# Two-layer graph network with routed mixture-of-experts feed-forward blocks

A Trainium2 kernel in Tile, and a series of changes to it. Each change is traced through the code, then its result is given.

The kernel runs a graph layer, a 64-expert top-6 feed-forward layer, a second graph layer and an 8-expert top-1 feed-forward layer over 1024 tokens. `moe` is a software pipeline over units: each trip of `for u in range(NU + 3)` handles `gate_up(u)`, `yout(u - 2)` and `scatter(u - 2)`, while `gather(u + lead)` fetches token rows ahead of use. In the final layer units 0 to 7 are shared-expert blocks and units 8 to 15 are the eight experts; `hook(u)` calls `g1_route(xc, NT + u)`, which finishes routing while the shared units run. TensorE multiplies split fp16 weights into eight PSUM banks, VectorE and ScalarE evacuate them, and GpSimd issues the indirect gathers and scatters. Tile derives the semaphores from the order in which the code traces reads and writes, and gives each tag its `bufs` slots.

## The inputs

The reference program's inputs, by name, type and shape:

~~~text
x: float32 [1024, 512]
src: int32 [16384]
dst: int32 [16384]
L0_gnn_W: float32 [512, 512]
L0_gnn_b: float32 [512]
L0_gnn_diffusion_weights: float32 [4]
L0_ffn_router_w: float32 [64, 512]
L0_ffn_bias: float32 [64]
L0_ffn_shared_w_gate: float32 [2, 256, 512]
L0_ffn_shared_w_up: float32 [2, 256, 512]
L0_ffn_shared_w_down: float32 [2, 512, 256]
L0_ffn_w_gate: float32 [64, 256, 512]
L0_ffn_w_up: float32 [64, 256, 512]
L0_ffn_w_down: float32 [64, 512, 256]
L1_gnn_wc: float32 [512, 512]
L1_gnn_wn: float32 [512, 512]
L1_gnn_bias: float32 [512]
L1_ffn_gate_w: float32 [8, 512]
L1_ffn_w1: float32 [8, 256, 512]
L1_ffn_w2: float32 [8, 512, 256]
L1_ffn_w3: float32 [8, 256, 512]
L1_ffn_sw1: float32 [256, 512]
L1_ffn_sw2: float32 [512, 256]
~~~

## The kernel

This version passes the check below. Parts that the changes do not touch are left out, as marked.

~~~python
import math
from contextlib import ExitStack
import numpy as np
import concourse.bass as bass
import concourse.tile as tile
from concourse import mybir
from concourse.masks import make_identity
F32 = mybir.dt.float32
F16 = mybir.dt.float16
I32 = mybir.dt.int32
U32 = mybir.dt.uint32
AF = mybir.ActivationFunctionType
ALU = mybir.AluOpType
AX = mybir.AxisListType
PSUM = bass.MemoryType.PSUM
DRAM = bass.MemoryType.DRAM
P = 128
NTOK = 1024
D = 512
NT = 8
NE = 64
F = 256
CAP = 192
TOPK = 6
NEDGE = 16384
WB = 32
NB = NTOK // WB
WT = 5
XS = 16.0
WS = 64.0
PS = XS * WS
CS = 64.0
WF = (4, 3, 3)
WQ = (3, 3, 4)
def bc(ap, shape):
    return ap.broadcast_to(shape)
class Kern:
    def __init__(self, tc, A, es, dbg=None):
        self.tc, self.nc, self.A, self.es, self.dbg = tc, tc.nc, A, es, dbg or {}
    def T(self, lbl, i):
        if "rec" in self.dbg:
            self.dbg["rec"].append((lbl, i.ins.name))
        return i
    def pool(self, name, bufs=1, **kw):
        return self.es.enter_context(self.tc.tile_pool(name=name, bufs=bufs, **kw))
    def setup(self):
# ... lines 47 to 51 left out
        for i in range(8):
            t = pp.tile([P, 512], F32, name=f"bank{i}")
# ... lines 54 to 56 left out
        self.id16 = cp.tile([P, P], F16, name="id16")
        make_identity(nc, self.id16)
        self.id32 = cp.tile([P, P], F32, name="id32")
        make_identity(nc, self.id32)
        self.iota = cp.tile([P, 256], F16, name="iota")
        nc.gpsimd.iota(self.iota, pattern=[[1, 256]], base=0, channel_multiplier=0,
                       allow_small_or_imprecise_dtypes=True)
        self.ones = cp.tile([P, P], F16, name="ones")
        nc.vector.memset(self.ones, 1.0)
        self.mhalf = cp.tile([P, 1], F32, name="mhalf")
        nc.vector.memset(self.mhalf, -0.5)
    def ln_stats(self, x):
        nc, sp = self.nc, self.sp
        st = sp.tile([P, 6], F32, name="ln_st")
        nc.vector.bn_stats(st, x)
        mv = sp.tile([P, 2], F32, name="ln_mv")
        nc.vector.bn_aggr(mv, st)
        ve = sp.tile([P, 1], F32, name="ln_ve")
        nc.vector.tensor_scalar(ve, mv[:, 1:2], 1e-5, None, ALU.add)
        rs = sp.tile([P, 1], F32, name="ln_rs")
        nc.gpsimd.tensor_tensor(rs, ve, self.mhalf, ALU.pow)
        nb = sp.tile([P, 1], F32, name="ln_nb")
        nc.vector.scalar_tensor_tensor(nb, mv[:, 0:1], -1.0, rs, ALU.mult, ALU.mult)
        return rs, nb
    def ln_norm(self, out, x):
        rs, nb = self.ln_stats(x)
        self.nc.scalar.activation(out, x, AF.Identity, bias=nb, scale=rs)
# ... lines 84 to 92 left out
    def split_w(self, wh, wl, w):
        nc = self.nc
        nc.scalar.activation(wh, w, AF.Copy, scale=WS)
        nc.vector.scalar_tensor_tensor(wl, w, WS, wh, ALU.mult, ALU.subtract)
    def bias_row(self, pool, name, ap):
        nc = self.nc
        n = ap.shape[-1]
        b = pool.tile([1, n], F32, name=name)
        nc.sync.dma_start(b, ap)
        bh = pool.tile([1, n], F16, name=name + "h")
        bl = pool.tile([1, n], F16, name=name + "l")
# ... lines 104 to 106 left out
    def bias_mm(self, out, b):
        nc = self.nc
        nc.tensor.matmul(out, self.ones[0:1, :], b[0], start=True, stop=False)
        nc.tensor.matmul(out, self.ones[0:1, :], b[1], start=False, stop=False)
    def mm3(self, out, lh, ll, rh, rl, start, stop):
        nc = self.nc
        nc.tensor.matmul(out, lh, rh, start=start, stop=False)
        nc.tensor.matmul(out, lh, rl, start=False, stop=False)
        nc.tensor.matmul(out, ll, rh, start=False, stop=stop)
    def edges(self, gp, C):
        nc, A, tc = self.nc, self.A, self.tc
        ed = A["edges"]
        NJ = NEDGE // P
        e0 = gp.tile([P, NJ, 2], I32, name="e0")
        nc.sync.dma_start(e0, ed[:NEDGE, :].rearrange("(p t) c -> p t c", p=P))
        self.e0 = e0
        df = gp.tile([P, NJ], F16, name="df")
        nc.vector.tensor_copy(df, e0[:, :, 1])
        blk0 = gp.tile([P, NB, NJ], F16, name="blk0")
# ... lines 126 to 129 left out
        self.ioS = gp.tile([P, P, 2 * WT], F16, name="ioS")
        nc.gpsimd.iota(self.ioS, pattern=[[1, P], [0, 2 * WT]], base=0, channel_multiplier=0,
                       allow_small_or_imprecise_dtypes=True)
        self.ioV = gp.tile([P, 256, WT], F16, name="ioV")
        nc.gpsimd.iota(self.ioV, pattern=[[1, 256], [0, WT]], base=0, channel_multiplier=0,
                       allow_small_or_imprecise_dtypes=True)
        blkn = gp.tile([P, NB], F32, name="blkn")
        nc.gpsimd.iota(blkn, pattern=[[1, NB]], base=0, channel_multiplier=0,
                       allow_small_or_imprecise_dtypes=True)
        cmp = gp.tile([P, NB, NJ], F16, name="cmp")
# ... lines 140 to 146 left out
        st_f = gp.tile([P, NB], F32, name="st_f")
        nc.vector.tensor_reduce(st_f, st_ps.rearrange("p (b j) -> p b j", b=NB), AX.X, ALU.add)
        st_i = gp.tile([P, NB], I32, name="st_i")
        nc.vector.tensor_copy(st_i, st_f)
        win = gp.tile([P, NB, WT, 2], I32, name="win")
        lo = gp.tile([P, NB, WT], F16, name="lo")
        vv = gp.tile([P, NB, WT], F16, name="vv")
        bad = gp.tile([P, NB, WT], F32, name="bad")
        Cv = C.rearrange("p h (b d) -> p b h d", d=WB)
        GB = 4
        for g in range(NB // GB):
# ... lines 158 to 164 left out
            for b in range(g * GB, g * GB + GB, 2):
                bank = self.bk[2 + (b // 2) % 3]
                S = gp.tile([P, P, 2 * WT], F16, name="ohS", bufs=2)
# ... lines 168 to 170 left out
                for h in range(2):
                    V = gp.tile([P, 256, WT], F16, name="ohV", bufs=3)
# ... lines 173 to 177 left out
        tot = gp.tile([P, 1], F32, name="tot")
        nc.vector.tensor_reduce(tot, bad.rearrange("p a b -> p (a b)"), AX.X, ALU.add)
        toth = gp.tile([P, 1], F16, name="toth")
        nc.vector.tensor_copy(toth, tot)
        nc.tensor.matmul(self.bk[1][:, 0:1], self.ones, toth, start=True, stop=True)
        flag = self.cp.tile([P, 1], I32, name="flag")
        nc.vector.tensor_scalar(flag, self.bk[1][:, 0:1], float(NB * WT * P - NEDGE), None, ALU.subtract)
        return flag
    def codes(self, gp, src, dst, lo, vv, bad, blk, shape):
        nc = self.nc
        t = [gp.tile(shape, I32, name=f"code{k}") for k in range(5)]
# ... lines 189 to 212 left out
    def edges_general(self, gp, C, flag):
        nc, tc = self.nc, self.tc
        NJ = NEDGE // P
        self.resid = self.dp.tile([P, NT, NTOK], F16, name="resid")
        with tc.If(nc.values_load(flag[0:1, 0:1], min_val=0, max_val=NEDGE) > 0):
            cd = self.dp.tile([P, NT, NTOK], F16, name="cd")
            src, dst = self.e0[:, :, 0], self.e0[:, :, 1]
            t = [gp.tile([P, NJ], I32, name=f"gc{k}") for k in range(5)]
            lo = gp.tile([P, NJ], F32, name="glo")
# ... lines 222 to 227 left out
            blk = gp.tile([P, 1], F32, name="gblk")
            nc.vector.memset(blk, 0.0)
            bad = gp.tile([P, NJ], F32, name="gbad")
            vv = gp.tile([P, NJ], F32, name="gvv")
            with tc.For_i(0, NTOK, WB) as b0:
                nc.vector.tensor_tensor(bad, t[4], bc(blk, [P, NJ]), ALU.not_equal)
                nc.vector.scalar_tensor_tensor(vv, bad, 1024.0, t[3], ALU.mult, ALU.add)
                for j in range(NJ):
                    S = gp.tile([P, P], F16, name="gS", bufs=2)
                    nc.vector.tensor_scalar(S, self.iota[:, :P], lo[:, j:j + 1], None, ALU.is_equal)
                    V = gp.tile([P, 256], F16, name="gV", bufs=2)
# ... lines 239 to 241 left out
                ct = gp.tile([P, NT, WB], F16, name="gct")
                nc.vector.tensor_copy(ct, ps)
                rt = gp.tile([P, NT, WB], F16, name="grt")
# ... lines 245 to 247 left out
                rr = gp.tile([P, NT], F32, name="grr")
# ... lines 249 to 252 left out
    def gnn0(self, xc, prefetch, x1_done):
        nc, A, tc = self.nc, self.A, self.tc
        with ExitStack() as left:
            ga = left.enter_context(tc.tile_pool(name="g0a", bufs=1))
            ch, cl = [ga.tile([P, NT, D], F16, name="ch0")], [ga.tile([P, NT, D], F16, name="cl0")]
            acc = ga.tile([P, NT, D], F32, name="acc")
            rs = ga.tile([P, NT, 2], F32, name="rs")
            dw = ga.tile([P, 4], F32, name="dw")
            nc.sync.dma_start(dw, A["dw"].partition_broadcast(P))
            w0 = ga.tile([P, 1], F32, name="w0")
            nc.vector.tensor_scalar(w0, dw[:, 0:1], 1.0 / PS, None, ALU.mult)
            with tc.tile_pool(name="cnt", bufs=1, side="right") as cp:
                C = cp.tile([P, NT, NTOK], F16, name="C")
                with tc.tile_pool(name="edge", bufs=1, side="right") as ep:
                    self.flag = self.edges(ep, C)
                    W = ep.tile([P, 4, D], F32, name="W")
                    nc.scalar.dma_start(W, A["W0"].rearrange("(c p) n -> p c n", p=P))
                    Wh = ep.tile([P, 4, D], F16, name="Wh")
                    Wl = ep.tile([P, 4, D], F16, name="Wl")
                    self.split_w(Wh, Wl, W)
                    bias = self.bias_row(ep, "b0", A["b0"])
                    for i in range(NT):
                        xn = ep.tile([P, D], F32, name="xn", bufs=2)
                        xTh = ep.tile([P, 4, P], F16, name="xTh", bufs=2)
                        xTl = ep.tile([P, 4, P], F16, name="xTl", bufs=2)
# ... lines 278 to 286 left out
                gb = left.enter_context(tc.tile_pool(name="g0b", bufs=1))
                B = gb.tile([P, NT, NTOK], F16, name="B")
                self.CT = cp.tile([P, NT, NTOK], F16, name="CT")
# ... lines 290 to 292 left out
            r1 = ga.tile([P, NT], F32, name="r1")
            nc.vector.tensor_tensor(r1, rs[:, :, 0], rs[:, :, 1], ALU.add)
            rinv = ga.tile([P, NT], F32, name="rinv")
            nc.vector.tensor_scalar(r1, r1, 1.0, 1.0, ALU.add, ALU.max)
            nc.vector.reciprocal(rinv, r1)
            wr = ga.tile([P, 3, NT], F32, name="wr")
# ... lines 299 to 314 left out
            with tc.tile_pool(name="g0c", bufs=1) as gc:
                ch.append(gc.tile([P, NT, D], F16, name="ch1"))
                cl.append(gc.tile([P, NT, D], F16, name="cl1"))
# ... lines 318 to 320 left out
            rp = self.rp.enter_context(tc.tile_pool(name="route", bufs=1, side="right"))
# ... lines 322 to 324 left out
    def moe_persist(self, mp):
        self.nE = mp.tile([1, NE], I32, name="nE")
        self.idg = mp.tile([P, 2, NE], I32, name="idg")
        self.ids = mp.tile([P, 2, NE], I32, name="ids")
        self.G = mp.tile([P, 2, NE], F32, name="G")
        self.moe_consts(mp)
    def moe_setup(self, mp):
        nc, A = self.nc, self.A
        self.xs = self.dp.tile([NTOK, 2 * D], F16, name="xs")
        rw = mp.tile([P, 4, NE], F32, name="rw")
        nc.scalar.dma_start(rw, A["router"].rearrange("(c p) n -> p c n", p=P))
        self.rwh = mp.tile([P, 4, NE], F16, name="rwh")
        self.rwl = mp.tile([P, 4, NE], F16, name="rwl")
        self.split_w(self.rwh, self.rwl, rw)
        self.rb = self.bias_row(mp, "rb", A["rbias"])
        self.ioE = mp.tile([P, NE, TOPK], F16, name="ioE")
        nc.gpsimd.iota(self.ioE, pattern=[[1, NE], [0, TOPK]], base=0, channel_multiplier=0,
                       allow_small_or_imprecise_dtypes=True)
        self.ioC = mp.tile([P, CAP, TOPK], F16, name="ioC")
        nc.gpsimd.iota(self.ioC, pattern=[[1, CAP], [0, TOPK]], base=0, channel_multiplier=0,
                       allow_small_or_imprecise_dtypes=True)
        self.eq = mp.tile([P, NT, NE, TOPK], F16, name="eq")
    def moe_consts(self, mp):
        nc = self.nc
        self.tri = mp.tile([P, P], F16, name="tri")
# ... lines 350 to 352 left out
        self.tid = mp.tile([P, NT], F32, name="tid")
        nc.gpsimd.iota(self.tid, pattern=[[P, NT]], base=1, channel_multiplier=1,
                       allow_small_or_imprecise_dtypes=True)
        self.dump = mp.tile([P, 2], F32, name="dump")
        nc.gpsimd.iota(self.dump, pattern=[[P, 2]], base=NTOK + 1, channel_multiplier=1,
                       allow_small_or_imprecise_dtypes=True)
    def ln_scaled(self, x):
        nc, sp = self.nc, self.sp
        st = sp.tile([P, 6], F32, name="ln_st")
        nc.vector.bn_stats(st, x)
        mv = sp.tile([P, 2], F32, name="ln_mv")
        nc.vector.bn_aggr(mv, st)
        ve = sp.tile([P, 1], F32, name="ln_ve")
        nc.vector.tensor_scalar(ve, mv[:, 1:2], 1e-5, 1.0 / (XS * XS), ALU.add, ALU.mult)
        rs = sp.tile([P, 1], F32, name="ln_rs")
        nc.gpsimd.tensor_tensor(rs, ve, self.mhalf, ALU.pow)
        nb = sp.tile([P, 1], F32, name="ln_nb")
        nc.vector.scalar_tensor_tensor(nb, mv[:, 0:1], -1.0, rs, ALU.mult, ALU.mult)
        return rs, nb
    def ln_rows(self, x, xr, scr, stats=None):
        nc = self.nc
        rs, nb = stats or self.ln_scaled(x)
        nc.scalar.activation(xr[:, :D], x, AF.Identity, bias=nb, scale=rs)
        nc.scalar.activation(scr, x, AF.Identity, bias=nb, scale=rs)
        nc.gpsimd.tensor_tensor(xr[:, D:], scr, xr[:, :D], ALU.subtract)
    def route(self, rp, x, i):
        nc, sp = self.nc, self.sp
        ts = slice(i * P, (i + 1) * P)
        xr = rp.tile([P, 2 * D], F16, name="xr", bufs=2)
        scr = rp.tile([P, D], F32, name="scr", bufs=2)
# ... lines 383 to 393 left out
        m8 = sp.tile([P, 8], F32, name="m8")
        nc.vector.max(m8, lg)
        nm = sp.tile([P, 1], F32, name="nm")
        nc.vector.tensor_scalar(nm, m8[:, 0:1], -1.0 / PS, None, ALU.mult)
        ex = sp.tile([P, NE], F32, name="ex", bufs=2)
        zs = sp.tile([P, 1], F32, name="zs")
        nc.scalar.activation(ex, lg, AF.Exp, bias=nm, scale=1.0 / PS, accum_out=zs)
        e8 = sp.tile([P, 8], F32, name="e8")
        nc.vector.max(e8, ex)
        i8 = sp.tile([P, 8], U32, name="i8")
        nc.vector.max_index(i8, e8, ex)
        idf = sp.tile([P, TOPK], F16, name="idf")
# ... lines 406 to 413 left out
        rz = sp.tile([P, 1], F32, name="rz")
        nc.vector.reciprocal(rz, zs)
        p6 = sp.tile([P, TOPK], F32, name="p6")
        ps = sp.tile([P, 1], F32, name="ps")
        nc.vector.tensor_scalar(p6, e8[:, :TOPK], rz, 1e-9, ALU.mult, ALU.add, accum_out=ps)
        rg = sp.tile([P, 1], F32, name="rg")
        nc.vector.reciprocal(rg, ps)
        g6 = sp.tile([P, TOPK], F32, name="g6")
        nc.vector.tensor_scalar(g6, p6, rg, 1024.0, ALU.mult, ALU.mult)
        gh = sp.tile([P, TOPK], F16, name="gh")
        nc.vector.tensor_copy(gh, g6)
        gl = sp.tile([P, TOPK], F16, name="gl")
        nc.vector.tensor_tensor(gl, g6, gh, ALU.subtract)
        R = rp.tile([P, 3, NE, TOPK], F16, name="R", bufs=2)
# ... lines 428 to 430 left out
        t0 = rp.tile([P, NE, TOPK], F16, name="t0", bufs=2)
        nc.vector.tensor_tensor(t0, eq, bc(pre.unsqueeze(2), [P, NE, TOPK]), ALU.mult)
        sl = sp.tile([P, TOPK], F32, name="sl")
        nc.vector.tensor_reduce(sl, t0.rearrange("p e k -> p k e"), AX.X, ALU.add)
        slh = sp.tile([P, TOPK], F16, name="slh")
        nc.vector.tensor_copy(slh, sl)
        OS = rp.tile([P, CAP, TOPK], F16, name="OS", bufs=2)
# ... lines 438 to 447 left out
    def lists(self, rp):
# ... lines 449 to 455 left out
        for h in range(2):
# ... lines 457 to 459 left out
            z = rp.tile([P, NE], F32, name="z", bufs=2)
            nc.vector.tensor_scalar(z[:n], b[:, :NE], 0.0, self.dump[:n, h:h + 1], ALU.is_equal, ALU.mult)
            nc.vector.scalar_tensor_tensor(self.ids[:n, h], z[:n], -1.0, b[:, :NE], ALU.add, ALU.add)
            g = rp.tile([P, NE], F32, name="g", bufs=2)
# ... lines 464 to 466 left out
    def acc_init(self, pool):
        nc = self.nc
        self.acc = [self.dp.tile([NTOK + CAP, D], F32, name=f"acc{k}") for k in range(2)]
        zero = pool.tile([P, 2 * D], F32, name="wf0", bufs=WF[0])[:, :D]
# ... lines 471 to 476 left out
    def shared_early(self, ep, xc, todo):
        nc = self.nc
        for q, (s, i) in enumerate(todo):
# ... lines 480 to 484 left out
            sg = ep.tile([P, 2 * P], F32, name="sge")
            nc.scalar.activation(sg, bank[:, :2 * P], AF.Silu, scale=1.0 / PS)
            h32 = ep.tile([P, 2 * P], F32, name="h32e")
            nc.vector.scalar_tensor_tensor(h32, bank[:, 2 * P:], XS / PS, sg, ALU.mult, ALU.mult)
            hh = ep.tile([P, 2 * P], F16, name="hhe")
            nc.vector.tensor_copy(hh, h32)
            hl = ep.tile([P, 2 * P], F16, name="hle")
# ... lines 492 to 504 left out
    def wload(self, k):
# ... lines 506 to 513 left out
        wf = self.wp.tile([P, 1024], F32, name=f"wf{k}", bufs=WF[k])
        self.nc.sync.dma_start(wf, src)
        self.raw[key, k] = wf
    def wconv(self, key, k, dst=None):
        self.wconv_hi(key, k, dst)
        self.wconv_lo()
    def wconv_hi(self, key, k, dst=None):
        wh, wl = dst or [self.wq.tile([P, 1024], F16, name=f"w{h}{k}", bufs=WQ[k]) for h in "hl"]
        self.nc.scalar.activation(wh, self.raw[key, k], AF.Copy, scale=WS)
        self.W[key, k] = (wh, wl)
        self.low.append((key, k))
    def wconv_lo(self):
        for key, k in self.low:
            wh, wl = self.W[key, k]
            self.nc.vector.scalar_tensor_tensor(wl, self.raw.pop((key, k)), WS, wh, ALU.mult, ALU.subtract)
            self.wload(k)
        self.low = []
    def shared_conv(self, pool):
        for s in range(2):
            for k in range(3):
                self.wconv((0, NE + s), k, [pool.tile([P, 1024], F16, name=f"s{h}{s}{k}") for h in "hl"])
    def wcn_conv(self, q):
        d = [self.sh.tile([P, 1024], F16, name=f"s{h}0{q}") for h in "hl"]
        self.wconv(("wcn", q), q % 2, d)
    def wresume(self):
        held, self.hold, self.held = self.held, False, []
        for k in held:
            self.wload(k)
    def gu_mm(self, outs, w, xts, n):
        wh, wl = w
        for f in range(2):
            for c in range(4):
                s = slice(c * F + f * P, c * F + f * P + P)
                self.mm3(outs[f], wh[:, s], wl[:, s], xts[c], xts[4 + c], c == 0, c == 3)
    def down_mm(self, y, hh, hl, w):
        wh, wl = w
        for f in range(2):
            d = slice(f * D, f * D + D)
            self.nc.tensor.matmul(y, hh[f], wh[:, d], start=f == 0, stop=False)
            self.nc.tensor.matmul(y, hh[f], wl[:, d], start=False, stop=False)
            self.nc.tensor.matmul(y, hl[f], wh[:, d], start=False, stop=f == 1)
    def gather_tiles(self, pool):
        self.GL, self.xas, self.xbs = 4, [], []
        for n, l, m in ((P, self.xas, self.GL), (CAP - P, self.xbs, self.GL - 1)):
            for k in range(m):
                t = pool.tile([n, 2 * D], F16, name=f"x{n}_{k}", bufs=1)
                self.nc.vector.memset(t, 0.0)
                l.append(t)
    def moe(self, ep, xc, units, L):
        nc, tc = self.nc, self.tc
        final = "out" in L
        NU = len(units)
# ... lines 566 to 569 left out
        XG, XR, XT, SG, H, Y = {}, {}, {}, {}, {}, {}
        NV, NP, NA = {}, {}, {}
        ta, tb = self.bk[6].bitcast(F16), self.bk[7].bitcast(F16)
        def unit(u):
            return units[u] if 0 <= u < NU else (None, None)
        def expert(fn):
            def f(u, *a):
                kind, e = unit(u)
                if kind == "e":
                    fn(u, e, *a)
            return f
        def anyunit(fn):
            def f(u, *a):
                kind, e = unit(u)
                if kind:
                    fn(u, kind, e, *a)
            return f
# ... lines 587 to 589 left out
        def pieces(u):
            out = []
            while todo:
                t, e, k = todo[0]
                j = order.index(e) - WQ[k]
                free = j < 0 or when[order[j]] + k // 2 * 2 < u
                if t > u + 1 and (len(out) == 3 or not free):
                    break
                assert free
                out.append(((lay, e), k))
                todo.pop(0)
            while not todo and extra and len(out) < 3:
                key, k = extra[0]
                if key[0] == 1:
                    j = len(order) + key[1] - WQ[k]
                    if j >= len(order) or when[order[j]] + k // 2 * 2 >= u:
                        break
                out.append(extra.pop(0))
            return out
        @expert
        def count(u, e):
            NV[u] = nc.tensor.value_load(L["nE"][0:1, e:e + 1], min_val=0, max_val=NTOK)
        @expert
        def countp(u, e):
            NP[u] = nc.gpsimd.value_load(L["nE"][0:1, e:e + 1], min_val=0, max_val=NTOK)
        @expert
        def counta(u, e):
            NA[u] = nc.scalar.value_load(L["nE"][0:1, e:e + 1], min_val=0, max_val=NTOK)
# ... lines 618 to 626 left out
        ROWS = self.dbg.get("rows", ((32, 64, 96, P), (32, 64)))
        COLS = self.dbg.get("cols", (64, 96, P, 160, CAP))
        def rows(v, fa, fc):
            tiers(v, ROWS[0], fa)
            with tc.If(v > P):
                tiers(v, [P + n for n in ROWS[1]], lambda n: fc(n - P))
        @expert
        def gather(u, e):
            k, j = order.index(e) % GL, order.index(e) % (GL - 1)
            def one(t, h, n):
                self.T(("gath", u), nc.gpsimd.indirect_dma_start(
                    out=t[:n], out_offset=None, in_=L["xs"],
                    in_offset=bass.IndirectOffsetOnAxis(ap=L["idg"][:n, h, e:e + 1], axis=0)))
            rows(NP[u], lambda n: one(xas[k], 0, n), lambda n: one(xbs[j], 1, n))
            XG[u] = (xas[k], xbs[j])
        @expert
        def gatherx(u, e):
            if not final:
                return
            k = order.index(e) % 2
            def one(t, h, n):
                nc.gpsimd.indirect_dma_start(
                    out=t[:n], out_offset=None, in_=L["base"],
                    in_offset=bass.IndirectOffsetOnAxis(ap=L["idg"][:n, h, e:e + 1], axis=0))
            rows(NP[u], lambda n: one(xras[k], 0, n), lambda n: one(xrbs[k], 1, n))
            XR[u] = (xras[k], xrbs[k])
        @expert
        def trans(u, e):
            xa = XG[u][0]
            for q in range(8):
                self.T(("trans", u), nc.tensor.transpose(ta[:, q * P:(q + 1) * P], xa[:, q * P:(q + 1) * P], self.id16))
        @expert
        def transC(u, e):
            xb = XG[u][1]
            for q in range(8):
                nc.tensor.transpose(tb[:, q * 64:(q + 1) * 64], xb[:, q * P:(q + 1) * P], self.id16[:64, :64])
        @expert
        def evac(u, e):
            XT[u] = xts[order.index(e) % 2]
            self.T(("evac", u), nc.vector.tensor_copy(XT[u][:, :, :P], ta.rearrange("p (q n) -> p q n", q=8)))
        @expert
        def evacC(u, e):
            t = XT[u][:, :, P:]
            v = tb[:, :512].rearrange("p (q n) -> p q n", q=8)
            with tc.If(NA[u] > P) as c:
                nc.scalar.activation(t, v, AF.Copy)
            with c.Else():
                nc.scalar.activation(t[:, :, :1], v[:, :, :1], AF.Copy)
        @anyunit
        def gate_up(u, kind, e):
            banks = self.bk[2 * (u % 2):2 * (u % 2) + 2]
            if kind == "s":
                s, i = e
                x = [self.xT[:, q, i * P:(i + 1) * P] for q in range(8)]
                ws, m = ([W[("sw", 0), 2]] if final else [W[(0, NE + s), k] for k in range(2)]), P
            else:
                x = [XT[u][:, q] for q in range(8)]
                ws, m = [W.pop(((lay, e), k)) for k in range(2)], CAP
            def body(n):
                for b, w in zip(banks, ws):
                    self.gu_mm([b[:, f * m:f * m + n] for f in range(2)], w, [t[:, :n] for t in x], n)
            if kind == "s":
                body(P)
                return
            tiers(NV[u], COLS, body)
        @anyunit
        def silu(u, kind, e):
            bg = self.bk[2 * (u % 2)]
            n = 2 * CAP if kind == "e" else 2 * P
            sg = ep.tile([P, 2 * CAP], F32, name="sg")
            fn = AF.Gelu if final and kind == "s" else AF.Silu
            self.T(("silu", u), nc.scalar.activation(sg[:, :n], bg[:, :n], fn, scale=1.0 / PS))
            SG[u] = sg
        @anyunit
        def hprod(u, kind, e):
            bu = self.bk[2 * (u % 2) + 1]
            n = 2 * CAP if kind == "e" else 2 * P
            if final and kind == "s":
                sg = SG.pop(u)
                hh = ep.tile([P, 2 * CAP], F16, name="hh", bufs=3)
                nc.vector.tensor_scalar(hh[:, :n], sg[:, :n], XS, None, ALU.mult)
                hl = ep.tile([P, 2 * CAP], F16, name="hl", bufs=3)
                nc.vector.scalar_tensor_tensor(hl[:, :n], sg[:, :n], XS, hh[:, :n], ALU.mult, ALU.subtract)
                H[u] = (hh, hl)
                return
            h32 = ep.tile([P, 2 * CAP], F32, name="h32")
            self.T(("h32", u), nc.vector.scalar_tensor_tensor(h32[:, :n], bu[:, :n], XS / PS, SG.pop(u)[:, :n],
                                                              ALU.mult, ALU.mult))
            hh = ep.tile([P, 2 * CAP], F16, name="hh", bufs=3)
            nc.vector.tensor_copy(hh[:, :n], h32[:, :n])
            H[u] = (h32, hh)
        @anyunit
        def hlow(u, kind, e):
            if final and kind == "s":
                return
            h32, hh = H[u]
            n = 2 * CAP if kind == "e" else 2 * P
            hl = ep.tile([P, 2 * CAP], F16, name="hl", bufs=3)
            eng = nc.gpsimd if kind == "e" else nc.vector
            self.T(("hl", u), eng.tensor_tensor(hl[:, :n], h32[:, :n], hh[:, :n], ALU.subtract))
            H[u] = (hh, hl)
        @anyunit
        def down(u, kind, e):
            hh, hl = H[u]
            m = CAP if kind == "e" else P
            w = W[(lay, e), 2] if kind == "e" else W[("sw", 1), 2] if final else W[(0, NE + e[0]), 2]
            v = lambda t: [t[:, f * m:f * m + P] for f in range(2)]
            self.down_mm(self.bk[4], v(hh), v(hl), w)
        @expert
        def downC(u, e):
            hh, hl = H.pop(u)
            w = W.pop(((lay, e), 2))
            y = self.bk[5][:CAP - P]
            v = lambda t: [t[:, f * CAP + P:f * CAP + CAP] for f in range(2)]
            with tc.If(NV[u] > P) as c:
                self.down_mm(y, v(hh), v(hl), w)
            with c.Else():
                for f in range(6):
                    nc.tensor.matmul(y[:, :16], v(hh)[0], w[0][:, :16], start=f == 0, stop=f == 5)
        @anyunit
        def yout(u, kind, e):
            if kind == "s":
                i = e[1]
                sc = 1.0 if final else 0.5
                nc.vector.scalar_tensor_tensor(xc[:, i], self.bk[4], sc / PS, xc[:, i], ALU.mult, ALU.add)
                if final:
                    nc.sync.dma_start(L["base"][i * P:(i + 1) * P, :], xc[:, i])
                return
            ys = ep.tile([P, D], F32, name="ys0", bufs=3)
            if final:
                nc.vector.scalar_tensor_tensor(ys, self.bk[4], 1.0 / PS, XR[u][0], ALU.mult, ALU.add)
            else:
                self.T(("ys", u), nc.scalar.activation(ys, self.bk[4], AF.Copy, scale=L["G"][:, 0, e:e + 1]))
            Y[u] = ys
        @expert
        def youtC(u, e):
            ys = ycs[order.index(e) % 2]
            if final:
                nc.vector.scalar_tensor_tensor(ys, self.bk[5][:CAP - P], 1.0 / PS, XR[u][1], ALU.mult, ALU.add)
                Y[u] = (Y[u], ys)
                return
            g = L["G"][:CAP - P, 1, e:e + 1]
            with tc.If(NA[u] > P) as c:
                nc.scalar.activation(ys, self.bk[5][:CAP - P], AF.Copy, scale=g)
            with c.Else():
                nc.scalar.activation(ys[:, :1], self.bk[5][:CAP - P, :1], AF.Copy, scale=g)
            Y[u] = (Y[u], ys)
        @expert
        def scatter(u, e):
            k = order.index(e)
            def one(a, ys, h, n):
                off = bass.IndirectOffsetOnAxis(ap=L["ids"][:n, h, e:e + 1], axis=0)
                if final:
                    d = nc.gpsimd.indirect_dma_start(out=L["out"], out_offset=off, in_=ys[:n], in_offset=None,
                                                     bounds_check=NTOK - 1, oob_is_err=False)
                    tc.declare_no_dep(d.ins, group="rows", reason="every token's row is written once")
                    tc.add_to_no_dep_group("rows", d.ins)
                    return
                self.T(("scat", u), nc.gpsimd.indirect_dma_start(
                    out=self.acc[a % 2], out_offset=off, in_=ys[:n], in_offset=None, compute_op=ALU.add))
            ya, yc = Y.pop(u)
            def onec(n):
                one(k + 1, yc, 1, n)
            rows(NP[u], lambda n: one(k, ya, 0, n), onec)
        xts, ycs, xras, xrbs = [], [], [], []
        if final:
            for k in range(2):
                for n, l in ((P, xras), (CAP - P, xrbs)):
                    t = ep.tile([n, D], F32, name=f"r{n}_{k}", bufs=1)
                    nc.gpsimd.memset(t, 0.0)
                    l.append(t)
        for k in range(2):
            xts.append(ep.tile([P, 8, CAP], F16, name=f"xt{k}", bufs=1))
            ycs.append(ep.tile([CAP - P, D], F32, name=f"yc{k}", bufs=1))
        lead = L.get("lead", GL)
        hook, tail = L.get("hook", lambda u: None), L.get("tail", lambda u: None)
        for u in range(lead):
            countp(u)
            gather(u)
        count(0)
        counta(0)
# ... lines 808 to 813 left out
        for u in range(NU + 3):
# ... lines 815 to 821 left out
            evac(u + 1)
# ... lines 823 to 825 left out
            hook(u)
            todo_now = pieces(u)
            for k, (e, q) in enumerate(todo_now):
                if k == 2:
                    silu(u)
                if e[0] == "wcn":
                    self.wcn_conv(e[1])
                else:
                    self.wconv(e, q)
            if len(todo_now) < 3:
# ... lines 836 to 838 left out
            countp(u + lead)
            gather(u + lead)
# ... lines 841 to 843 left out
    def counts(self, gp):
# ... lines 845 to 850 left out
        ct = gp.tile([P, NT], F32, name="ct")
# ... lines 852 to 854 left out
    def gnn1_init(self, sc):
        self.sc = sc
        self.b1 = sc.tile([P, D], F32, name="b1")
        self.nc.sync.dma_start(self.b1, self.A["b1"].partition_broadcast(P))
        self.g1 = {}
    def g1_load(self, i):
        t = self.wp.tile([P, 2 * D], F32, name="wf2", bufs=WF[2])
        for q, a in enumerate(self.acc):
            self.nc.scalar.dma_start(t[:, q * D:q * D + D], a[i * P:(i + 1) * P, :])
        self.g1["a", i] = t
    def g1_x(self, xc, i):
        nc = self.nc
        x, t = xc[:, i], self.g1.pop(("a", i))
        (nc.vector if i < 2 else nc.gpsimd).tensor_tensor(x, x, t[:, :D], ALU.add)
        nc.vector.tensor_tensor(x, x, t[:, D:], ALU.add)
        xn = self.sc.tile([P, D], F32, name="scr", bufs=2)
        self.ln_norm(xn, x)
        self.g1["n", i] = xn
    def g1_t(self, i):
        xn, bank = self.g1.pop(("n", i)), self.bk[6 + i % 2]
        for c in range(4):
            self.nc.tensor.transpose(bank[:, c * P:(c + 1) * P], xn[:, c * P:(c + 1) * P], self.id32)
    def g1_split(self, i):
        nc = self.nc
        v = self.bk[6 + i % 2].rearrange("p (c n) -> p c n", c=4)
        xh, xl = [self.sc.tile([P, 4, P], F16, name=f"xT{h}1", bufs=2) for h in "hl"]
# ... lines 881 to 883 left out
    def g1_mm(self, xc, i):
        xh, xl = self.g1.pop(("x", i))
        for o, q in zip(self.bk[2 * (i % 2):], (0, 2)):
            for c in range(4):
                wh, wl = [w[:, c % 2 * D:c % 2 * D + D] for w in self.W[("wcn", q + c // 2), c // 2]]
                self.mm3(o, xh[:, c], xl[:, c], wh, wl, c == 0, c == 3)
        self.nc.gpsimd.tensor_tensor(xc[:, i], xc[:, i], self.b1, ALU.add)
    def g1_out(self, xc, i):
        nc = self.nc
        if i % 2 == 0:
            n = [f"s{h}1{i // 2}" if i < 6 else f"b{h}" for h in "hl"]
            p = self.sh if i < 6 else self.sc
            self.g1["b", i // 2] = [p.tile([P, 2 * D], F16, name=m) for m in n]
        al, be = self.bk[2 * (i % 2)], self.bk[2 * (i % 2) + 1]
        bh, bl = self.beta(i)
        nc.vector.scalar_tensor_tensor(xc[:, i], al, 1.0 / PS, xc[:, i], ALU.mult, ALU.add)
        nc.scalar.activation(bh, be, AF.Copy, scale=CS / PS)
        nc.vector.scalar_tensor_tensor(bl, be, CS / PS, bh, ALU.mult, ALU.subtract)
    def beta(self, j):
        return [t[:, j % 2 * D:j % 2 * D + D] for t in self.g1["b", j // 2]]
    def g1_step(self, xc, s):
        ok = lambda i: 0 <= i < NT
        if s == NT:
            t = self.sp.tile([P, 1], F32, name="gl1")
            self.nc.scalar.activation(t, self.mhalf, AF.Gelu)
        if s == -2:
            for i in range(3):
                self.g1_load(i)
        if ok(s + 1):
            self.g1_t(s + 1)
        if ok(s):
            self.g1_mm(xc, s)
        if ok(s - 1):
            self.g1_out(xc, s - 1)
        if ok(s + 1):
            self.g1_split(s + 1)
        if ok(s + 2):
            self.g1_x(xc, s + 2)
        if s > -2 and ok(s + 4):
            self.g1_load(s + 4)
    def gamma(self, xc, i, js):
        nc = self.nc
        ts = slice(i * P, (i + 1) * P)
        bank = self.bk[i % 3]
        for j in js:
            for q, b in enumerate(self.beta(j)):
                nc.tensor.matmul(bank, self.CT[:, j, ts], b, start=j + q == 0, stop=j + q == NT)
    def gamma_out(self, xc, i):
        self.nc.vector.scalar_tensor_tensor(xc[:, i], self.bk[i % 3], self.cinv[:, i:i + 1], xc[:, i],
                                            ALU.mult, ALU.add)
    def gnn1_resid(self, gp, xc):
        nc, tc = self.nc, self.tc
        with tc.If(nc.values_load(self.flag[0:1, 0:1], min_val=0, max_val=NEDGE) > 0):
            for i in range(NT):
                r = gp.tile([P, NTOK], F16, name="xr", bufs=2)
# ... lines 939 to 942 left out
                rT = gp.tile([P, NTOK], F16, name="xr", bufs=2)
# ... lines 944 to 949 left out
    def ffn1_setup(self, mp):
        nc, A = self.nc, self.A
        self.xs1 = self.dp.tile([NTOK, 2 * D], F16, name="xs1")
        self.base1 = self.dp.tile([NTOK, D], F32, name="base1")
        rw = mp.tile([P, 4, 8], F32, name="rw1")
        nc.sync.dma_start(rw, A["router1"].rearrange("(c p) n -> p c n", p=P))
        self.rw1 = (mp.tile([P, 4, 8], F16, name="rw1h"), mp.tile([P, 4, 8], F16, name="rw1l"))
        self.split_w(*self.rw1, rw)
        self.eq1 = mp.tile([P, NT, 8], F16, name="eq1")
        self.sl1 = mp.tile([P, NT], F32, name="sl1")
        self.R1 = mp.tile([P, NT, 8], F16, name="R1")
        self.nE1 = mp.tile([P, 8], I32, name="nE1")
        self.most1 = mp.tile([P, 1], I32, name="most1")
        self.idg1 = mp.tile([P, 2, 8], I32, name="idg1")
        self.ids1 = mp.tile([P, 2, 8], I32, name="ids1")
    def r1_norm(self, x, i, stats):
        xr = self.sc.tile([P, 2 * D], F16, name="xr", bufs=2)
        scr = self.sc.tile([P, D], F32, name="scr", bufs=2)
        self.ln_rows(x, xr, scr, stats)
        self.nc.sync.dma_start(self.xs1[i * P:(i + 1) * P, :], xr)
        self.g1["r", i] = xr
    def r1_trans(self, i):
        nc, xr, tb = self.nc, self.g1.pop(("r", i)), self.bk[4].bitcast(F16)
        for q in range(8):
            nc.tensor.transpose(tb[:, q * P:(q + 1) * P], xr[:, q * P:(q + 1) * P], self.id16)
        nc.scalar.activation(self.xT[:, :, i * P:(i + 1) * P], tb.rearrange("p (q n) -> p q n", q=8), AF.Copy)
    def r1_logits(self, i):
# ... lines 977 to 981 left out
        ls = sp.tile([P, 8], F32, name="ls")
        nc.vector.tensor_copy(ls, lg)
        m8 = sp.tile([P, 8], F32, name="m8")
        nc.vector.max(m8, ls)
        i8 = sp.tile([P, 8], U32, name="i8")
        nc.vector.max_index(i8, m8, ls)
        idf = sp.tile([P, 1], F32, name="idf1")
# ... lines 989 to 991 left out
    def r1_slots(self, i):
        nc, sp = self.nc, self.sp
        pre = self.bk[3][:, 8:16]
        for t in range(i + 1):
            nc.tensor.matmul(pre, self.tri if t == i else self.ones, self.eq1[:, t], start=(t == 0), stop=(t == i))
        t0 = sp.tile([P, 8], F32, name="t01")
        nc.vector.scalar_tensor_tensor(t0, pre, 1.0, self.eq1[:, i], ALU.mult, ALU.mult,
                                       accum_out=self.sl1[:, i:i + 1])
        OS = self.sc.tile([P, CAP], F16, name="OS1", bufs=2)
        nc.vector.tensor_scalar(OS, self.iota[:, :CAP], self.sl1[:, i:i + 1], None, ALU.is_equal)
        self.g1["s", i] = OS
        if i == NT - 1:
            cn = self.bk[3][:, 16:24]
            for t in range(NT):
                nc.tensor.matmul(cn, self.ones, self.eq1[:, t], start=(t == 0), stop=(t == NT - 1))
            nc.vector.tensor_copy(self.nE1, cn)
            mx = sp.tile([P, 1], F32, name="mx1")
            nc.vector.tensor_reduce(mx, cn, AX.X, ALU.max)
            nc.vector.tensor_copy(self.most1, mx)
    def r1_lists(self, i):
# ... lines 1012 to 1014 left out
        if i == NT - 1:
            for h, b in enumerate((self.bk[6][:, :8], self.bk[7][:CAP - P, :8])):
                self.list1(self.idg1[:, h], self.ids1[:, h], b, h)
    def g1_route(self, xc, g):
        ok = lambda i: 0 <= i < NT
        def stage(lag, f):
            for i in (g - lag, g - lag - 1):
                if ok(i) and (i == g - lag) == (i < NT - 1):
                    f(i)
        stage(5, self.r1_lists)
        stage(4, self.r1_slots)
        stage(3, self.r1_logits)
        if ok(g - 1):
            self.r1_norm(xc[:, g - 1], g - 1, self.g1.pop(("ln", g - 1)))
        self.wconv_lo()
        if ok(g):
            self.gamma(xc, g, range(NT // 2))
        stage(2, self.r1_trans)
        self.prefetch1()
        if ok(g):
            self.gamma(xc, g, range(NT // 2, NT))
            self.gamma_out(xc, g)
            self.g1["ln", g] = self.ln_scaled(xc[:, g])
    def list1(self, idg, ids, b, h):
        nc, sp, n = self.nc, self.sp, b.shape[0]
        nc.vector.tensor_scalar(idg[:n], b, 1.0, 0.0, ALU.subtract, ALU.max)
        z = sp.tile([P, 8], F32, name="z1")
        nc.vector.tensor_scalar(z[:n], b, 0.0, self.dump[:n, h:h + 1], ALU.is_equal, ALU.mult)
        nc.vector.scalar_tensor_tensor(ids[:n], z[:n], -1.0, b, ALU.add, ALU.add)
    def ffn1_prefetch(self, sw):
        todo = [("sw", q) for q in range(2)] + [((1, e), k) for e in range(max(WQ)) for k in range(3) if e < WQ[k]]
        def step(n=1):
            self.wconv_lo()
            for _ in range(min(n, len(todo))):
                key, k = todo.pop(0)
                if key == "sw":
                    self.wconv_hi((key, k), 2, [sw.tile([P, 1024], F16, name=f"sw{h}{k}") for h in "hl"])
                else:
                    self.wconv_hi(key, k)
        return step
    def ffn1_rest(self, rp):
        nc, tc, sp, L = self.nc, self.tc, self.sp, self.L1
        v = nc.values_load(self.most1[0:1, 0:1], min_val=0, max_val=NTOK)
        with tc.If(v > CAP):
            lo = rp.tile([P, 1], F32, name="lo1")
            nc.vector.memset(lo, float(CAP))
            with tc.For_i(0, 7, 1) as _:
                for i in range(NT):
                    s = sp.tile([P, 1], F32, name="sr")
                    nc.vector.tensor_tensor(s, self.sl1[:, i:i + 1], lo, ALU.subtract)
                    OS = rp.tile([P, P], F16, name="OSr", bufs=2)
                    nc.vector.tensor_scalar(OS, self.iota[:, :P], s, None, ALU.is_equal)
                    nc.tensor.matmul(self.bk[6][:, :8], OS, self.R1[:, i], start=i == 0, stop=i == NT - 1)
                idg = rp.tile([P, 8], I32, name="idgr")
                ids = rp.tile([P, 8], I32, name="idsr")
                self.list1(idg, ids, self.bk[6][:, :8], 0)
                for e in range(8):
                    w = []
                    for k in range(3):
                        wf = rp.tile([P, 1024], F32, name="wfr")
                        nc.sync.dma_start(wf, L["w"][e, :, k * 1024:k * 1024 + 1024])
                        wh = rp.tile([P, 1024], F16, name=f"whr{k}")
                        wl = rp.tile([P, 1024], F16, name=f"wlr{k}")
                        self.split_w(wh, wl, wf)
                        w.append((wh, wl))
                    xg = rp.tile([P, 2 * D], F16, name="xgr")
                    xb = rp.tile([P, D], F32, name="xbr")
                    for t, src in ((xg, L["xs"]), (xb, L["base"])):
                        nc.gpsimd.indirect_dma_start(out=t, out_offset=None, in_=src,
                                                     in_offset=bass.IndirectOffsetOnAxis(ap=idg[:, e:e + 1], axis=0))
                    tb = self.bk[4].bitcast(F16)
                    for q in range(8):
                        nc.tensor.transpose(tb[:, q * P:(q + 1) * P], xg[:, q * P:(q + 1) * P], self.id16)
                    xt = rp.tile([P, 8, P], F16, name="xtr")
# ... lines 1089 to 1091 left out
                    sg = rp.tile([P, 2 * P], F32, name="sgr")
                    nc.scalar.activation(sg, self.bk[0][:, :2 * P], AF.Silu, scale=1.0 / PS)
                    h32 = rp.tile([P, 2 * P], F32, name="h32r")
                    nc.vector.scalar_tensor_tensor(h32, self.bk[1][:, :2 * P], XS / PS, sg, ALU.mult, ALU.mult)
                    hh = rp.tile([P, 2 * P], F16, name="hhr")
                    hl = rp.tile([P, 2 * P], F16, name="hlr")
# ... lines 1098 to 1101 left out
                    ys = rp.tile([P, D], F32, name="ysr")
                    nc.vector.scalar_tensor_tensor(ys, self.bk[2], 1.0 / PS, xb, ALU.mult, ALU.add)
                    nc.gpsimd.indirect_dma_start(
                        out=L["out"], out_offset=bass.IndirectOffsetOnAxis(ap=ids[:, e:e + 1], axis=0), in_=ys,
                        in_offset=None, bounds_check=NTOK - 1, oob_is_err=False)
                nc.vector.tensor_scalar(lo, lo, float(P), None, ALU.add)
def build(tc, A, dbg=None):
    nc = tc.nc
    with ExitStack() as es:
        K = Kern(tc, A, es, dbg)
# ... lines 1112 to 1114 left out
        xc = main.tile([P, NT, D], F32, name="xc")
        for i in range(NT):
            nc.scalar.dma_start(xc[:, i], A["x"][i * P:(i + 1) * P, :])
        K.cres = main.tile([P, NT], F32, name="cres")
        nc.vector.memset(K.cres, 0.0)
        K.cinv = main.tile([P, NT], F32, name="cinv")
# ... lines 1121 to 1123 left out
        K.ctd = K.dp.tile([P, NT, NTOK], F16, name="ctd")
        shx = es.enter_context(ExitStack())
        K.rp = es.enter_context(ExitStack())
        def prefetch():
# ... lines 1128 to 1130 left out
            K.sh = shx.enter_context(tc.tile_pool(name="sh", bufs=1, side="right"))
            K.xT = K.sh.tile([P, 8, NTOK], F16, name="xT")
            K.shared_conv(K.sh)
            K.moe_setup(K.rp.enter_context(tc.tile_pool(name="rc", bufs=1, side="right")))
        K.gnn0(xc, prefetch, lambda rp, i: K.route(rp, xc[:, i], i))
        K.wq = K.pool("wq")
        L0 = dict(layer=0, nE=K.nE, idg=K.idg, ids=K.ids, G=K.G, xs=K.xs)
        for e, k in ((0, 0), (0, 1), (1, 0), (1, 1), (0, 2)):
            K.wconv((0, e), k)
        n0, n1, n2 = K.dbg.get("ns", (8, 4, 4))
        todo = [(0, i) for i in range(NT)] + [(1, i) for i in range(NT)]
        gx = es.enter_context(ExitStack())
        K.gather_tiles(gx.enter_context(tc.tile_pool(name="gx", bufs=1)))
        with tc.tile_pool(name="se", bufs=2) as se:
# ... lines 1145 to 1155 left out
        L0["extra"] = [(("wcn", q), q % 2) for q in range(4)]
        off = len(units) + K.dbg.get("off", 1)
        L0["tail"] = lambda u: K.g1_step(xc, u - off) if u - off >= -2 else None
        with tc.tile_pool(name="ep", bufs=2) as ep:
            K.moe(ep, xc, units, L0)
        x2p = K.pool("x2p")
        K.CT = K.sh.tile([P, NT, NTOK], F16, name="xT")
        K.xT = x2p.tile([P, 8, NTOK], F16, name="xT1")
        K.prefetch1 = K.ffn1_prefetch(x2p)
        for s in range(len(units) + 3 - off, NT + 1):
            K.g1_step(xc, s)
            if s == 4:
# ... lines 1168 to 1170 left out
            if s > 4:
                K.prefetch1()
        K.gnn1_resid(K.sc, xc)
        for g in range(NT):
            K.g1_route(xc, g)
        shx.close()
        L1 = K.L1 = dict(layer=1, lead=3, w=A["w1e"], nE=K.nE1, idg=K.idg1, ids=K.ids1, xs=K.xs1, base=K.base1, out=A["o"])
        L1["hook"] = lambda u: K.g1_route(xc, NT + u)
        with tc.tile_pool(name="ep1", bufs=2) as ep:
            K.moe(ep, xc, [("s", ("g", i)) for i in range(NT)] + [("e", e) for e in range(8)], L1)
        with tc.tile_pool(name="rest", bufs=1) as rp:
            K.ffn1_rest(rp)
def host(inputs):
    g = {k: np.asarray(v) for k, v in inputs.items()}
    a = {}
    a["x"] = g["x"]
    a["edges"] = np.concatenate([np.stack([g["src"], g["dst"]], 1).astype(np.int32, copy=False),
                                 np.full((WT * P, 2), -1, np.int32)], 0)
    a["W0"] = g["L0_gnn_W"]
# ... lines 1190 to 1201 left out
    a["router1"] = np.ascontiguousarray(g["L1_ffn_gate_w"].T)
    a["w1e"] = np.concatenate([lay(g["L1_ffn_w1"]), lay(g["L1_ffn_w3"]), lay(g["L1_ffn_w2"])], 2)
    a["sw"] = np.concatenate([lay(g["L1_ffn_sw1"][None])[0], lay(g["L1_ffn_sw2"][None])[0]], 1)
    return a
def kernel(**inputs):
    import concourse.bacc as bacc
    from concourse.bass_utils import run_bass_kernel_spmd
    nc = bacc.Bacc("TRN2", target_bir_lowering=False, num_devices=1)
    arrays, A = {}, {}
    for name, a in host(inputs).items():
        arrays[f"in_{name}_dram"] = a
        A[name] = nc.dram_tensor(f"in_{name}_dram", a.shape, mybir.dt.from_np(a.dtype), kind="ExternalInput").ap()
    A["o"] = nc.dram_tensor("out_0_dram", (NTOK, D), F32, kind="ExternalOutput").ap()
    with tile.TileContext(nc, schedule_with_timeline_sim=True) as tc:
        build(tc, A)
    r = run_bass_kernel_spmd(nc, [arrays], core_ids=[0])
    return r.results[0]["out_0_dram"]
~~~

## The check

Each version is built for the chip and then run in the instruction-level simulator with its race detector on. The run must end, and the outputs must be finite and agree with the reference within bounds. A version can fail by a data race (a PSUM bank conflict among them), a semaphore race, a deadlock, NaN or inf, wrong values, a read of memory that it has not written, or a refusal by the build. The simulator fills memory that was never written with NaN and refuses most reads of bytes that still belong to an earlier tile. Tile gives a tile its slot at its first write; tiles of one tag take their slots in the order in which the code first writes them, while other ready work may be reordered; a deadlock over slots is found when the kernel is built.

## Change 1, to the kernel above

~~~diff
--- before.py
+++ after.py
@@ -786,6 +786,8 @@
                     out=self.acc[a % 2], out_offset=off, in_=ys[:n], in_offset=None, compute_op=ALU.add))
             ya, yc = Y.pop(u)
             def onec(n):
+                if final:
+                    nc.gpsimd.tensor_tensor(yc[:n], yc[:n], XR[u][1][:n], ALU.add)
                 one(k + 1, yc, 1, n)
             rows(NP[u], lambda n: one(k, ya, 0, n), onec)
         xts, ycs, xras, xrbs = [], [], [], []
@@ -798,9 +800,8 @@
         for k in range(2):
             xts.append(ep.tile([P, 8, CAP], F16, name=f"xt{k}", bufs=1))
             ycs.append(ep.tile([CAP - P, D], F32, name=f"yc{k}", bufs=1))
-        lead = L.get("lead", GL)
         hook, tail = L.get("hook", lambda u: None), L.get("tail", lambda u: None)
-        for u in range(lead):
+        for u in range(GL):
             countp(u)
             gather(u)
         count(0)
@@ -819,11 +820,11 @@
             transC(u + 1)
             downC(u - 2)
             gate_up(u)
+            hook(u)
             evac(u + 1)
             yout(u - 2)
             youtC(u - 2)
             evacC(u + 1)
-            hook(u)
             todo_now = pieces(u)
             for k, (e, q) in enumerate(todo_now):
                 if k == 2:
@@ -836,8 +837,8 @@
                 silu(u)
             hprod(u)
             hlow(u - 1)
-            countp(u + lead)
-            gather(u + lead)
+            countp(u + GL)
+            gather(u + GL)
             gatherx(u - 1)
             scatter(u - 2)
             tail(u)
~~~

The change adds XR[u][1] to yc on GpSimd in onec for the final layer, starts gathers GL units ahead in both layers, and calls hook before evac. Two things are to be checked: whether XR[u][1] enters each scattered row of yc exactly once, and whether idg1 and nE1 are fully written by g1_route before gather(u + GL) and countp(u + GL) read them.

`youtC` in the final layer already writes `self.bk[5][:CAP - P]` times `1.0 / PS` plus `XR[u][1]` into `ys`, which becomes `yc`. `onec` now adds `XR[u][1][:n]` again, so a scattered row past slot 128 carries the residual twice. This fault can first act in `scatter(8)`, at u = 10.

The first expert unit is 8, so with GL = 4 `countp(8)` and `gather(8)` are traced at u = 4. `hook(4)` is `g1_route` with g = 12. `stage(4, self.r1_slots)` runs i = 7 when i equals g - 5, which is g = 12, so `nE1` is written before `countp(8)`.

`stage(5, self.r1_lists)` runs i = 7 only when i equals g - 6, which is g = 13 and `hook(5)`. Only that call reaches `list1` on `self.idg1`. Moving `hook(u)` earlier inside a trip does not bring trip 5 ahead of trip 4. `gather(8)` therefore reads `L["idg"]` before any write to it, at least six trips before any doubled sum.

Verdict: it reads memory that it has not written, or goes out of bounds.

Result: the version read memory that it had not written, or went out of bounds.

~~~text
RuntimeError: Attempt to read data for sbuf tensor idg1_138 (id: 29) accessed memory that's uninitialized
~~~

## Change 2, to the kernel above

~~~diff
--- before.py
+++ after.py
@@ -777,10 +777,8 @@
             def one(a, ys, h, n):
                 off = bass.IndirectOffsetOnAxis(ap=L["ids"][:n, h, e:e + 1], axis=0)
                 if final:
-                    d = nc.gpsimd.indirect_dma_start(out=L["out"], out_offset=off, in_=ys[:n], in_offset=None,
-                                                     bounds_check=NTOK - 1, oob_is_err=False)
-                    tc.declare_no_dep(d.ins, group="rows", reason="every token's row is written once")
-                    tc.add_to_no_dep_group("rows", d.ins)
+                    nc.gpsimd.indirect_dma_start(out=L["out"], out_offset=off, in_=ys[:n], in_offset=None,
+                                                 bounds_check=NTOK - 1, oob_is_err=False)
                     return
                 self.T(("scat", u), nc.gpsimd.indirect_dma_start(
                     out=self.acc[a % 2], out_offset=off, in_=ys[:n], in_offset=None, compute_op=ALU.add))
~~~

The change drops the no-dependency declaration and group from the final layer's scatters into L["out"], leaving Tile to track them like other accesses. Two things are to be checked: whether the added ordering between scatters forms no cycle with the slot releases of ys0 and the reuse of ycs, and whether each row of L["out"] still receives its one intended write.

`scatter(u - 2)` and `yout(u - 2)` share a trip, so `ys0` of unit v is written and scattered in trip v + 2. With `bufs=3` its slot passes to unit v + 3, whose `yout` is traced in trip v + 5. `ycs` alternates over two tiles, so the next write of unit v's tile is in trip v + 4. A scatter now also waits for the previous scatter into `L["out"]`, which the same GpSimd queue issued earlier and whose completion needs nothing traced later. Every wait points to an earlier instruction, so no circle closes.

The offsets come from `ids`, untouched by the diff. In `list1` an occupied slot holds token number plus one in `b`, giving the token's row. An empty slot takes `dump`, which starts at `NTOK + 1`, so its offset is 1024 or more and `bounds_check=NTOK - 1` with `oob_is_err=False` drops it. Each token has one expert and one slot, so the scatters address distinct rows and their order does not alter the values.

Verdict: it passes the check.

Result: the version passed the check.

## Change 3, on top of change 2

~~~diff
--- before.py
+++ after.py
@@ -761,11 +761,7 @@
         @expert
         def youtC(u, e):
             ys = ycs[order.index(e) % 2]
-            if final:
-                nc.vector.scalar_tensor_tensor(ys, self.bk[5][:CAP - P], 1.0 / PS, XR[u][1], ALU.mult, ALU.add)
-                Y[u] = (Y[u], ys)
-                return
-            g = L["G"][:CAP - P, 1, e:e + 1]
+            g = 1.0 / PS if final else L["G"][:CAP - P, 1, e:e + 1]
             with tc.If(NA[u] > P) as c:
                 nc.scalar.activation(ys, self.bk[5][:CAP - P], AF.Copy, scale=g)
             with c.Else():
@@ -784,6 +780,8 @@
                     out=self.acc[a % 2], out_offset=off, in_=ys[:n], in_offset=None, compute_op=ALU.add))
             ya, yc = Y.pop(u)
             def onec(n):
+                if final:
+                    nc.gpsimd.tensor_tensor(yc[:n], yc[:n], XR[u][1][:n], ALU.add)
                 one(k + 1, yc, 1, n)
             rows(NP[u], lambda n: one(k, ya, 0, n), onec)
         xts, ycs, xras, xrbs = [], [], [], []
@@ -796,9 +794,8 @@
         for k in range(2):
             xts.append(ep.tile([P, 8, CAP], F16, name=f"xt{k}", bufs=1))
             ycs.append(ep.tile([CAP - P, D], F32, name=f"yc{k}", bufs=1))
-        lead = L.get("lead", GL)
         hook, tail = L.get("hook", lambda u: None), L.get("tail", lambda u: None)
-        for u in range(lead):
+        for u in range(GL):
             countp(u)
             gather(u)
         count(0)
@@ -834,8 +831,8 @@
                 silu(u)
             hprod(u)
             hlow(u - 1)
-            countp(u + lead)
-            gather(u + lead)
+            countp(u + GL)
+            gather(u + GL)
             gatherx(u - 1)
             scatter(u - 2)
             tail(u)
@@ -901,9 +898,6 @@
         return [t[:, j % 2 * D:j % 2 * D + D] for t in self.g1["b", j // 2]]
     def g1_step(self, xc, s):
         ok = lambda i: 0 <= i < NT
-        if s == NT:
-            t = self.sp.tile([P, 1], F32, name="gl1")
-            self.nc.scalar.activation(t, self.mhalf, AF.Gelu)
         if s == -2:
             for i in range(3):
                 self.g1_load(i)
@@ -1024,11 +1018,10 @@
         stage(3, self.r1_logits)
         if ok(g - 1):
             self.r1_norm(xc[:, g - 1], g - 1, self.g1.pop(("ln", g - 1)))
-        self.wconv_lo()
+        self.prefetch1()
         if ok(g):
             self.gamma(xc, g, range(NT // 2))
         stage(2, self.r1_trans)
-        self.prefetch1()
         if ok(g):
             self.gamma(xc, g, range(NT // 2, NT))
             self.gamma_out(xc, g)
@@ -1172,7 +1165,7 @@
         for g in range(NT):
             K.g1_route(xc, g)
         shx.close()
-        L1 = K.L1 = dict(layer=1, lead=3, w=A["w1e"], nE=K.nE1, idg=K.idg1, ids=K.ids1, xs=K.xs1, base=K.base1, out=A["o"])
+        L1 = K.L1 = dict(layer=1, w=A["w1e"], nE=K.nE1, idg=K.idg1, ids=K.ids1, xs=K.xs1, base=K.base1, out=A["o"])
         L1["hook"] = lambda u: K.g1_route(xc, NT + u)
         with tc.tile_pool(name="ep1", bufs=2) as ep:
             K.moe(ep, xc, [("s", ("g", i)) for i in range(NT)] + [("e", e) for e in range(8)], L1)
~~~

The change moves the final layer's XR[u][1] addition from youtC to onec, uses GL as lead in both layers, removes the Gelu warm-up and calls prefetch1 earlier. Two things are to be checked: whether every scattered yc row holds its full scaled product plus XR[u][1] once, and whether r1_lists has written idg1 before gather(u + GL) reads it.

`youtC` now has ScalarE write `self.bk[5][:CAP - P]` scaled by `1.0 / PS` over all of `ys` when `NA[u] > P`, and one column otherwise. `onec` runs only inside `rows` under `tc.If(v > P)`, on the same expert's count, so it sees the full product. It adds `XR[u][1][:n]`, gathered by `gatherx` with the same row tiers, once. The two `xrbs` tiles alternate, so the rows are still this expert's. That sum is right.

The dictionary loses `lead=3` and the loop uses GL = 4. Units 0 to 7 are shared and skipped by `@expert`, so the first real gather is `gather(8)`, now traced in trip u = 4. Its indices come from `L["idg"]`, which is `K.idg1`.

`idg1` is written by `list1`, called in `r1_lists` for i = 7. `stage(5, ...)` runs i = 7 when it equals g - 6, so g = 13, reached by `hook(5)` since g is `NT + u`. Trip 4 ends before trip 5 calls its hook. `nE1` is ready from `hook(4)`, but `gather(8)` reads indices that nothing has written.

Verdict: it reads memory that it has not written, or goes out of bounds.

Result: the version read memory that it had not written, or went out of bounds.

~~~text
RuntimeError: Attempt to read data for sbuf tensor idg1_138 (id: 29) accessed memory that's uninitialized
~~~
